# A change to a kernel

A Trainium2 kernel in Tile. Each change is traced through the code before it is run; then its result is given, and at the end why.

## The kernel

This version passes the check below.

~~~python
from contextlib import ExitStack
import numpy as np
import concourse.bass as bass
import concourse.tile as tile
from concourse import mybir
from concourse._compat import with_exitstack
from concourse.masks import make_identity
F32 = mybir.dt.float32
BF16 = mybir.dt.bfloat16
F32R = mybir.dt.float32r
AF = mybir.ActivationFunctionType
ALU = mybir.AluOpType
AX = mybir.AxisListType
PSUM = bass.MemoryType.PSUM
DRAM = bass.MemoryType.DRAM
P = 128
D = 512
H = 2048
HQ, HKV, HD = 32, 8, 16
G = HQ // HKV
SLOT = 32
W = 256
GROUP = 64
ROPE_BASE = 10000.0
LN_EPS = 1e-5
RMS_EPS = float(np.finfo(np.float32).eps)
DC = D // P
HC = H // P
@with_exitstack
def tile_macaron_block(
    ctx: ExitStack,
    tc: tile.TileContext,
    x: bass.AP,
    wq: bass.AP,
    bq: bass.AP,
    wk: bass.AP,
    bk: bass.AP,
    wv: bass.AP,
    bv: bass.AP,
    wo: bass.AP,
    bo: bass.AP,
    w_gate_up: bass.AP,
    w_proj: bass.AP,
    cos: bass.AP,
    sin: bass.AP,
    out: bass.AP,
):
    nc = tc.nc
    B, T, _ = x.shape
    NT = T // P
    NB = T // 512
    KV = HKV * HD
    const = ctx.enter_context(tc.tile_pool(name="const", bufs=1))
    xpool = ctx.enter_context(tc.tile_pool(name="xpool", bufs=(2 * NB + 1) * 4))
    small = ctx.enter_context(tc.tile_pool(name="small", bufs=4))
    ident = const.tile([P, P], F32, name="ident")
    make_identity(nc, ident)
    ident16 = const.tile([P, P], BF16, name="ident16")
    nc.vector.tensor_copy(ident16, ident)
    ones = const.tile([P, 1], F32, name="ones")
    nc.gpsimd.memset(ones, 1.0)
    mhalf = const.tile([P, 4], F32, name="mhalf")
    nc.gpsimd.memset(mhalf, -0.5)
    dram = ctx.enter_context(tc.tile_pool(name="dram", bufs=1, space=DRAM))
    d_w = dram.tile([5, P, DC, W], F32, name="d_w")
    ones_r = const.tile([P, P], F32R, name="ones_r")
    nc.vector.tensor_copy(ones_r, ones.to_broadcast([P, P]))
    d_guT = dram.tile([HC, 2, P, D], F32, name="d_guT")
    w_pT = [const.tile([P, D], F32R, name=f"w_pT{c}") for c in range(HC)]
    streamed = ctx.enter_context(tc.tile_pool(name="streamed", bufs=6))
    vs = const.tile([P, NT, HKV, SLOT], F32, name="vs")
    nc.gpsimd.memset(vs[:, :, :, HD:], 1.0)
    xt = {}
    def load_x(b, i):
        t = xpool.tile([P, D], F32, tag="x", name=f"x_{b}_{i}")
        nc.sync.dma_start(t, x[b, i * P : (i + 1) * P, :])
        xt[b, i] = t
    def gate_up_tile(name):
        return streamed.tile([P, DC, P], F32R, tag="guT", name=name)
    def ternary_weights(hc, wp, ps):
        w = wp.tile([P, 12, P], F32, tag="w", name=f"w_{hc}")
        r = slice(hc * P, (hc + 1) * P)
        ru = slice(H + hc * P, H + (hc + 1) * P)
        nc.sync.dma_start(w[:, 0:4, :], w_gate_up[r, :].rearrange("p (c k) -> p c k", k=P))
        nc.sync.dma_start(w[:, 4:8, :], w_gate_up[ru, :].rearrange("p (c k) -> p c k", k=P))
        nc.sync.dma_start(w[:, 8:12, :], w_proj[:, r].rearrange("(c p) k -> p c k", p=P))
        n = 12 * P
        ng = n // GROUP
        def sixteen(name, bufs=1):
            return wp.tile([P, n], BF16, tag=name, name=f"{name}_{hc}", bufs=bufs)
        wb = sixteen("wb", 2)
        nc.scalar.copy(wb, w.rearrange("p c k -> p (c k)"))
        mean = small.tile([P, ng], F32, tag="wmean", name=f"wmean_{hc}")
        nc.vector.tensor_reduce(
            mean, wb.rearrange("p (a k) -> p a k", k=GROUP), AX.X, ALU.add, apply_absolute_value=True
        )
        scale = small.tile([P, ng], BF16, tag="wscale", name=f"wscale_{hc}")
        nc.vector.tensor_scalar(scale, mean, 1.0 / GROUP, 1e-8, ALU.mult, ALU.max)
        wide = sixteen("wide")
        nc.scalar.copy(
            wide.rearrange("p (a k) -> p a k", k=GROUP),
            scale.unsqueeze(2).to_broadcast([P, ng, GROUP]),
        )
        bits = mybir.dt.uint16
        double = sixteen("double")
        nc.vector.tensor_scalar(double.bitcast(bits), wb.bitcast(bits), 0x7FFF, None, ALU.bitwise_and)
        nc.vector.tensor_scalar(double, double, 2.0, None, ALU.mult)
        mask = double
        nc.vector.tensor_tensor(mask, double, wide, ALU.is_gt)
        q = sixteen("wq", 2)
        nc.vector.tensor_scalar(q.bitcast(bits), wb.bitcast(bits), 0x8000, None, ALU.bitwise_and)
        nc.vector.tensor_tensor(q.bitcast(bits), q.bitcast(bits), wide.bitcast(bits), ALU.bitwise_or)
        nc.vector.tensor_tensor(q, q, wb, ALU.subtract)
        nc.vector.tensor_tensor(q, q, wb, ALU.add)
        nc.vector.tensor_tensor(q, q, mask, ALU.mult)
        w_guT = [gate_up_tile(f"guT_{hc}_{part}") for part in range(2)]
        for part in range(3):
            pt = ps.tile([P, DC, P], BF16, tag="gu", name=f"pw_{hc}_{part}")
            for c in range(DC):
                at = (part * DC + c) * P
                nc.tensor.transpose(pt[:, c, :], q[:, at : at + P], ident16)
            if part < 2:
                nc.scalar.copy(w_guT[part], pt)
                nc.sync.dma_start(
                    d_guT[hc, part], w_guT[part].rearrange("p c k -> p (c k)").bitcast(F32)
                )
            else:
                nc.scalar.copy(w_pT[hc].rearrange("p (c k) -> p c k", k=P), pt)
        return w_guT
    def attention_weights(n, wp, ps):
        src, at, r = [
            *[(wq, 0, r) for r in range(DC)],
            (wk, D, 0),
            (wv, D + KV, 0),
            *[(wo, D + 2 * KV, r) for r in range(DC)],
        ][n]
        w = wp.tile([P, D], F32, tag="wa", name=f"wa_{n}")
        nc.sync.dma_start(w, src[r * P : (r + 1) * P, :])
        pt = ps.tile([P, DC, P], F32, tag="gu", name=f"pwa_{n}")
        for c in range(DC):
            nc.tensor.transpose(pt[:, c, :], w[:, c * P : (c + 1) * P], ident)
        wT = wp.tile([P, DC, P], F32, tag="waT", name=f"waT_{n}")
        nc.scalar.copy(wT, pt)
        i, at = divmod(at + r * P, W)
        nc.sync.dma_start(d_w[i, :, :, at : at + P], wT)
    def inverse_root(dst, src, n):
        nc.gpsimd.tensor_tensor(dst, src, mhalf[:, :n], ALU.pow)
    def normal_rows(tiles, label, pool, tag, bufs=1):
        n = len(tiles)
        mv = small.tile([P, n, 2], F32, tag="mv", name=f"mv_{label}")
        for i, t in enumerate(tiles):
            st = small.tile([P, 6], F32, tag="st", name=f"st_{label}_{i}")
            nc.vector.bn_stats(st, t)
            nc.vector.bn_aggr(mv[:, i, :], st)
        var = small.tile([P, n], F32, tag="var", name=f"var_{label}")
        nc.vector.tensor_scalar(var, mv[:, :, 1], LN_EPS, None, ALU.add)
        rstd = small.tile([P, n], F32, tag="rstd", name=f"rstd_{label}")
        inverse_root(rstd, var, n)
        for i, t in enumerate(tiles):
            xn = pool.tile([P, D], F32, tag=tag, name=f"xn_{label}_{i}", bufs=bufs)
            nc.vector.tensor_scalar(
                xn, t, mv[:, i, 0:1], rstd[:, i : i + 1], ALU.subtract, ALU.mult
            )
            yield xn
    def turned(xn, label, ps, tag, dst, low=None):
        pt = ps.tile([P, DC, P], F32, tag=tag, name=f"pxn_{label}")
        for c in range(DC):
            nc.tensor.transpose(pt[:, c, :], xn[:, c * P : (c + 1) * P], ident)
        nc.scalar.copy(dst, pt)
        if low is not None:
            nc.vector.tensor_tensor(low, pt, dst.bitcast(F32), ALU.subtract)
    class FeedForward:
        AHEAD = 3
        def __init__(self, blocks, label, prepare=None, beside=None, begin=1):
            self.blocks, self.label, self.prepare, self.beside = blocks, label, prepare, beside
            self.begin = begin
            self.lag = 1 if prepare is not None else 2
            self.order = [(k, hc) for k in range(len(blocks)) for hc in range(HC)]
            self.inputs, self.pos, self.accs, self.weights = {}, {}, {}, {}
            self.later = []
            self.first = tc.tile_pool(name=f"x{label}", bufs=1, reuse_waits="tile")
            self.even = self.first.__enter__()
        def fetch(self, n, part):
            if n < len(self.order) and (self.prepare is None or self.order[n][0] > 0):
                k, hc = self.order[n]
                t = gate_up_tile(f"guT_{self.label}_{k}_{hc}_{part}")
                nc.sync.dma_start(t.rearrange("p c k -> p (c k)").bitcast(F32), d_guT[hc, part])
                self.weights.setdefault((k, hc), []).append(t)
        def tiles(self, k, some=range(4)):
            b, tb, _ = self.blocks[k]
            return [xt[b, tb * 4 + i] for i in some]
        def normalize(self, k, some, rows, ps, tag):
            if k not in self.inputs:
                pool = self.wp if k % 2 else self.even
                self.inputs[k] = [
                    pool.tile([P, DC, 512], F32R, tag=n, name=f"{n}_{self.label}_{k}", bufs=1)
                    for n in ("xT", "xL")
                ]
            xT, xL = self.inputs[k]
            label = f"{self.label}_{k}_{some[0]}"
            for i, xn in zip(some, normal_rows(self.tiles(k, some), label, rows, "xn")):
                cut = slice(i * P, (i + 1) * P)
                yield lambda: turned(xn, f"{label}_{i}", ps, tag, xT[:, :, cut], xL[:, :, cut])
        def hidden(self, k, hc):
            wp, ps, label = self.wp, self.ps, f"{self.label}_{k}_{hc}"
            gu = []
            for part in range(2):
                pg = ps.tile([P, 512], F32, tag="gu", name=f"gu_{label}_{part}")
                for c in range(DC):
                    for n, xp in enumerate(self.inputs[k]):
                        nc.tensor.matmul(
                            pg,
                            lhsT=self.weights[k, hc][part][:, c, :],
                            rhs=xp[:, c, :],
                            start=(c == 0 and n == 0),
                            stop=(c == DC - 1 and n == 1),
                        )
                gu.append(pg)
                self.fetch(self.order.index((k, hc)) + self.AHEAD, part)
            sg = wp.tile([P, 512], F32, tag="sg", name=f"sg_{label}", bufs=1)
            nc.scalar.activation(sg, gu[0], AF.Silu)
            h = wp.tile([P, 512], F32, tag="h", name=f"h_{label}")
            nc.vector.tensor_tensor(h, sg, gu[1], ALU.mult)
            if hc == 0:
                acc = wp.tile([P, 512], F32, tag="acc", name=f"acc_{label}")
                nc.gpsimd.tensor_tensor(acc, h, h, ALU.mult)
                self.accs[k] = [acc]
            else:
                acc = self.accs[k][0]
                sq = wp.tile([P, 512], F32, tag="sq", name=f"sq_{label}", bufs=1)
                nc.gpsimd.tensor_tensor(sq, h, h, ALU.mult)
                if (k, hc) == self.order[-1]:
                    self.accs[k].append(sq)
                else:
                    nc.gpsimd.tensor_tensor(acc, acc, sq, ALU.add)
            high = wp.tile([P, 512], F32R, tag="high", name=f"high_{label}", bufs=self.lag + 1)
            nc.scalar.copy(high, h)
            low = wp.tile([P, 512], F32R, tag="low", name=f"low_{label}", bufs=self.lag + 1)
            return (high, low), lambda: nc.vector.tensor_tensor(
                low, h, high.bitcast(F32), ALU.subtract
            )
        def project(self, k, hc, parts, some):
            if hc == 0 and 0 in some:
                self.pos[k] = [
                    self.ps.tile([P, D], F32, tag="po", name=f"po_{self.label}_{k}_{i}")
                    for i in range(4)
                ]
            for i in some:
                for n, h in enumerate(parts):
                    nc.tensor.matmul(
                        self.pos[k][i],
                        lhsT=h[:, i * P : (i + 1) * P],
                        rhs=w_pT[hc],
                        start=(hc == 0 and n == 0),
                        stop=(hc == HC - 1 and n == 1),
                    )
        def factors(self, k):
            label = f"{self.label}_{k}"
            pq = self.ps.tile([P, 4], F32, tag="gu", name=f"pq_{label}")
            for i in range(4):
                for n, acc in enumerate(self.accs[k]):
                    nc.tensor.matmul(
                        pq[:, i : i + 1],
                        lhsT=acc[:, i * P : (i + 1) * P],
                        rhs=ones,
                        start=(n == 0),
                        stop=(n == len(self.accs[k]) - 1),
                    )
            ms = small.tile([P, 4], F32, tag="ms", name=f"ms_{label}")
            nc.vector.tensor_scalar(ms, pq, 1.0 / H, RMS_EPS, ALU.mult, ALU.add)
            inv = small.tile([P, 4], F32, tag="inv", name=f"inv_{label}")
            inverse_root(inv, ms, 4)
            half = small.tile([P, 4], F32, tag="half", name=f"half_{label}")
            nc.vector.tensor_scalar(half, inv, 0.5, None, ALU.mult)
            return half
        def end(self, k, half):
            b, tb, which = self.blocks[k]
            new = waiting.pop(0) if which == "z" and waiting else None
            for i, t in enumerate(self.tiles(k)):
                nc.vector.scalar_tensor_tensor(
                    t, self.pos[k][i], half[:, i : i + 1], t, ALU.mult, ALU.add
                )
                if which == "z":
                    at = (tb * 4 + i) * P
                    nc.sync.dma_start(out[b, at : at + P, :], t)
                    if new is not None:
                        nb, ntb = new
                        self.later.append((2 + i, lambda i=i: load_x(nb, ntb * 4 + i)))
        def run(self):
            with tc.tile_pool(name=f"f{self.label}", bufs=2, reuse_waits="tile") as wp, tc.tile_pool(
                name=f"fp{self.label}", bufs=4, space=PSUM, reuse_waits="tile"
            ) as ps:
                self.wp, self.ps = wp, ps
                if 0 not in self.inputs:
                    for turn in self.normalize(0, [0, 1, 2, 3], wp, ps, "gu"):
                        turn()
                if self.prepare is not None:
                    self.chunks()
                else:
                    with tc.manual_schedule():
                        if self.beside is not None:
                            places.slow = True
                        self.chunks()
                        if self.beside is not None:
                            places.slow = False
                            places.rest()
            self.first.__exit__(None, None, None)
        def chunks(self):
            last = len(self.order) - 1
            due = []
            for n, (k, hc) in enumerate(self.order):
                if self.beside is not None:
                    places.piece()
                if self.prepare is not None:
                    made = self.prepare(k, hc, self.ps)
                    if made is not None:
                        self.weights[k, hc] = made
                parts, rest = self.hidden(k, hc)
                due.append((k, hc, parts))
                behind = due.pop(0) if len(due) > self.lag else None
                if behind is not None:
                    self.project(*behind, [0, 1])
                if self.beside is not None:
                    self.beside(self.ps, (n - self.begin) / (last - 1 - self.begin))
                if behind is not None:
                    self.project(*behind, [2, 3])
                    if behind[1] == HC - 1:
                        self.end(behind[0], self.factors(behind[0]))
                rest()
                if k + 1 < len(self.blocks) and 4 <= hc < 12 and hc % 2 == 0:
                    for turn in self.normalize(k + 1, [hc // 2 - 2], self.wp, self.ps, "gu"):
                        self.later.append((hc + 1, turn))
                for step in [step for step in self.later if step[0] == hc]:
                    self.later.remove(step)
                    step[1]()
            for i in range(4):
                for behind in due:
                    self.project(*behind, [i])
                if i == 1:
                    half = self.factors(k)
            self.end(k, half)
            if self.beside is not None:
                self.beside(self.ps, 1.0)
            for _, step in self.later:
                step()
    class Places:
        def __init__(self, pool):
            self.pool, self.order = pool, []
            self.issued, self.allowed, self.over, self.at = 0, 0, set(), {}
            self.pieces, self.slow = [], False
        def load(self, upto=None):
            if upto is not None:
                self.allowed = max(self.allowed, self.order.index(upto) + 1)
            while self.issued < self.allowed:
                n = self.issued
                if n >= 4 and self.order[n - 4] not in self.over:
                    return
                key = self.order[n]
                name = "_".join(map(str, key))
                tiles = [
                    self.pool.tile([P, T], F32R, tag=t, name=f"{t}_{name}") for t in ("p0", "p1", "p2")
                ]
                self.at[key] = tiles
                self.issued += 1
                self.pieces += LOADERS[key[0]](key, tiles)
                if not self.slow:
                    self.rest()
        def piece(self):
            if self.pieces:
                self.pieces.pop(0)()
        def rest(self):
            while self.pieces:
                self.piece()
        def done(self, key):
            self.over.add(key)
            self.load()
    def load_heads(key, tiles):
        _, b, g = key
        q, k = at[b].d_q, at[b].d_k
        sources = [q[g * G * HD : (g + 1) * G * HD].rearrange("m r t -> (m r) t")]
        for part in range(2):
            keys = k[part, g * HD : (g + 1) * HD].rearrange("d r t -> (d r) t")
            sources.append(keys.unsqueeze(0).to_broadcast([G, 2 * HD, T]))
        return [
            lambda t=t, src=src: nc.sync.dma_start(t.bitcast(F32), src)
            for t, src in zip(tiles, sources)
        ]
    def load_weights(n):
        def load(key, tiles):
            pieces = [
                lambda t=t, i=i: nc.sync.dma_start(
                    t.bitcast(F32), d_w[i].rearrange("p c k -> p (c k)")
                )
                for t, i in zip(tiles, range(*n))
            ]
            def tables():
                t = tiles[2].bitcast(F32)
                for src, at, m in ((bq, 0, D), (bk, D, KV), (bv, D + KV, KV)):
                    nc.sync.dma_start(t[:, at : at + m], src.partition_broadcast(P))
                for src, at in ((cos, D + 2 * KV), (sin, D + 2 * KV + NT * HD)):
                    nc.sync.dma_start(t[:, at : at + NT * HD], src.rearrange("p i d -> p (i d)"))
            return pieces + ([tables] if n[0] == 3 and key[1] < B else [])
        return load
    LOADERS = {
        "m": load_heads,
        "s": load_heads,
        "in": load_weights((0, 3)),
        "out": load_weights((3, 5)),
        "t1": lambda key, tiles: [],
        "t2": lambda key, tiles: [],
    }
    def attention_input_output(new, old, then):
        n_in = B if new is None else new.b
        with tc.tile_pool(name=f"ai{n_in}", bufs=1, reuse_waits="tile") as wp, tc.tile_pool(
            name=f"aip{n_in}", bufs=1, space=PSUM, reuse_waits="tile"
        ) as ps:
            put = old.project_out(wp, ps, 2 if new is not None else 6) if old is not None else None
            def follow(i):
                if i == 0:
                    for n in range(then.AHEAD):
                        for part in range(2):
                            then.fetch(n, part)
                for turn in then.normalize(0, [i], wp, ps, "pt"):
                    turn()
            if new is None:
                for i in range(6):
                    put(i, range(DC - 1))
                while old.after:
                    old.after.pop(0)()
                for i in range(NT):
                    put(i, range(DC - 1, DC) if i < 6 else range(DC))
                    if 2 <= i < 6:
                        follow(i - 2)
            else:
                steps = new.project_in(wp, ps)
                for n, step in enumerate(steps):
                    step()
                    if put is not None:
                        if 1 <= n < 3:
                            old.after.pop(0)()
                        for i in {3: (0, 1), 4: (2, 3), 8: (4,)}.get(n, ()):
                            put(i, range(DC))
                    if 5 <= n < 9:
                        follow(n - 5)
                places.done(("in", n_in))
                places.load(("m", n_in, 0))
                if put is not None:
                    for i in range(5, NT):
                        put(i, range(DC))
            for kind in ("out", "t1", "t2"):
                if new is not None or kind == "out":
                    places.done((kind, n_in))
    class Attention:
        STEPS = NB * NT
        ITEMS = NT * 2
        FIRST = 3
        EARLY = (2 * ITEMS + 10) * G
        def __init__(self, b):
            self.b = b
            self.d_q = dram.tile([D, 2, T], F32, tag="d_q", name=f"d_q_{b}", bufs=2)
            self.d_k = dram.tile([2, KV, 2, T], F32, tag="d_k", name=f"d_k_{b}", bufs=2)
            self.d_o = dram.tile([HQ, 2, HD, T], F32, tag="d_o", name=f"d_o_{b}", bufs=2)
            self.aT, self.after, self.when = {}, [], 0
            self.counts, self.turns = [0] * G, [0] * HKV
            self.pm, self.mT, self.mrows = {}, {}, {}
            self.early_rows = None
            self.turning = []
        def project_in(self, wp, ps):
            b = self.b
            w_in, aux = places.at["in", b], places.at["out", b][2].bitcast(F32)
            temporary = [t.bitcast(F32) for k in ("t1", "t2") for t in places.at[k, b]]
            b_qkv = aux[:, : D + 2 * KV]
            cos_sb, sin_sb = (
                aux[:, at : at + NT * HD].rearrange("p (i d) -> p i d", d=HD)
                for at in (D + 2 * KV, D + 2 * KV + NT * HD)
            )
            NH = HQ + HKV
            hh = HD // 2
            xTs, rotated = {}, {}
            def normalize(i):
                xTs[i] = wp.tile([P, DC, P], F32, tag="axT", name=f"axT_{b}_{i}", bufs=2)
                rows = self.early_rows if i == 0 else None
                if rows is None:
                    (rows,) = normal_rows([xt[b, i]], f"a_{b}_{i}", wp, "xn")
                turned(rows, f"a_{b}_{i}", ps, "pt", xTs[i])
            def project(i):
                pq = ps.tile([P, D], F32, tag="pq", name=f"pq_{b}_{i}")
                pkv = ps.tile([P, 2 * KV], F32, tag="pkv", name=f"pkv_{b}_{i}")
                for pd, w in zip((pq[:, :W], pq[:, W:], pkv), w_in):
                    for c in range(DC):
                        nc.tensor.matmul(
                            pd,
                            lhsT=xTs[i][:, c, :],
                            rhs=w.bitcast(F32)[:, c * W : (c + 1) * W],
                            start=(c == 0),
                            stop=(c == DC - 1),
                        )
                qkf, rotf, qcf, qrf = (
                    temporary[n][:, : NH * HD] for n in (i % 2, 2, 3, 4 + i % 2)
                )
                qk, rot, qc, qr = (
                    t.rearrange("p (h d) -> p h d", d=HD) for t in (qkf, rotf, qcf, qrf)
                )
                nc.vector.tensor_tensor(qkf[:, :D], pq, b_qkv[:, :D], ALU.add)
                nc.vector.tensor_tensor(qkf[:, D:], pkv[:, :KV], b_qkv[:, D : D + KV], ALU.add)
                nc.vector.tensor_tensor(
                    vs[:, i, :, :HD],
                    pkv[:, KV:].rearrange("p (h d) -> p h d", d=HD),
                    b_qkv[:, D + KV :].rearrange("p (h d) -> p h d", d=HD),
                    ALU.add,
                )
                c_all = cos_sb[:, i, :].unsqueeze(1).to_broadcast([P, NH, HD])
                s_lo = sin_sb[:, i, :hh].unsqueeze(1).to_broadcast([P, NH, hh])
                s_hi = sin_sb[:, i, hh:].unsqueeze(1).to_broadcast([P, NH, hh])
                nc.gpsimd.tensor_tensor(rot[:, :, :hh], qk[:, :, hh:], s_lo, ALU.mult)
                nc.gpsimd.tensor_tensor(rot[:, :, hh:], qk[:, :, :hh], s_hi, ALU.mult)
                nc.vector.tensor_tensor(qc, qk, c_all, ALU.mult)
                nc.vector.tensor_tensor(qr, qc, rot, ALU.add)
                rotated[i] = qrf
            def turn(i):
                qr = rotated.pop(i)
                at = slice(i * P, (i + 1) * P)
                pt = ps.tile([P, DC, P], F32, tag="pqT", name=f"pqT_{b}_{i}")
                pk = ps.tile([P, P], F32, tag="pkT", name=f"pkT_{b}_{i}")
                for c in range(DC):
                    nc.tensor.transpose(pt[:, c, :], qr[:, c * P : (c + 1) * P], ident)
                nc.tensor.transpose(pk, qr[:, D:], ident)
                high = wp.tile([P, DC + 1, P], F32R, tag="high", name=f"qh_{b}_{i}")
                low = wp.tile([P, DC + 1, P], F32R, tag="low", name=f"ql_{b}_{i}")
                for n, src in ((slice(0, DC), pt), (DC, pk)):
                    nc.scalar.copy(high[:, n], src)
                    nc.vector.tensor_tensor(low[:, n], src, high[:, n].bitcast(F32), ALU.subtract)
                for part, t in enumerate((high, low)):
                    nc.sync.dma_start(
                        self.d_q[:, part, at].rearrange("(c p) t -> p c t", p=P),
                        t[:, :DC, :].bitcast(F32),
                    )
                    for r in range(2):
                        nc.sync.dma_start(self.d_k[part, :, r, at], t[:, DC, :].bitcast(F32))
            def step(i):
                if i < NT:
                    normalize(i)
                if 1 <= i <= NT:
                    project(i - 1)
                if i >= 2:
                    turn(i - 2)
            return [lambda i=i: step(i) for i in range(NT + 2)]
        def divide(self, c, wp):
            b, at = self.b, slice(c * 8, (c + 1) * 8)
            n = 8 * T // P
            narrow = wp.tile([P, n], F32, tag="den", name=f"den_{b}_{c}", bufs=2)
            den = self.d_o[at, 1, 0, :]
            nc.sync.dma_start(narrow, den.rearrange("h (a t) -> h a t", t=n))
            d_r = dram.tile([8, T], F32, tag="d_r", name=f"d_r_{b}_{c}", bufs=2)
            a = wp.tile([P, T], F32, tag="aT", name=f"aT_{b}_{c}", bufs=DC)
            nc.sync.dma_start(a, self.d_o[at, 0])
            def invert():
                nc.vector.reciprocal(narrow, narrow)
                nc.sync.dma_start(d_r.rearrange("h (a t) -> h a t", t=n), narrow)
            def multiply():
                rec = wp.tile([P, T], F32, tag="rec", name=f"rec_{b}_{c}", bufs=1)
                nc.sync.dma_start(rec, d_r.unsqueeze(1).to_broadcast([8, HD, T]))
                nc.gpsimd.tensor_tensor(a, a, rec, ALU.mult)
                self.aT[c] = a
            self.after += [invert, multiply]
        def project_out(self, wp, ps, bufs):
            b = self.b
            w_out = [t.bitcast(F32) for t in places.at["out", b + 1][:2]]
            b_o = wp.tile([P, D], F32, tag="bo", name=f"bo_{b}")
            nc.sync.dma_start(b_o, bo.partition_broadcast(P))
            pas = {}
            def put(i, chunks):
                if 0 in chunks:
                    pas[i] = ps.tile([P, D], F32, tag="pa", name=f"pa_{b}_{i}", bufs=bufs)
                for n, w in enumerate(w_out):
                    for c in chunks:
                        product = nc.tensor.matmul(
                            pas[i][:, n * W : (n + 1) * W],
                            lhsT=self.aT[c][:, i * P : (i + 1) * P],
                            rhs=w[:, c * W : (c + 1) * W],
                            start=(n == 0 and c == 0),
                            stop=(n == 1 and c == DC - 1),
                        )
                        if c == chunks[0] and n == 0:
                            tc.keep_in_program_order(product)
                if DC - 1 in chunks:
                    ao = wp.tile([P, D], F32, tag="ao", name=f"ao_{b}_{i}")
                    nc.vector.tensor_tensor(ao, pas[i], b_o, ALU.add)
                    nc.gpsimd.tensor_tensor(xt[b, i], xt[b, i], ao, ALU.add)
            return put
        def maxima(self, j, ps, bufs, passes):
            g, n = divmod(self.counts[j], self.ITEMS)
            self.counts[j] += 1
            i, half = divmod(n, 2)
            q, *k = places.at["m", self.b, g]
            if g not in self.pm:
                self.pm[g] = ring.tile([P, NT, G, 2], F32, tag="pm", name=f"pm_{self.b}_{g}")
            pm = self.pm[g]
            tag = "sm" if bufs < 4 else "gu"
            s = ps.tile([P, 512], F32, tag=tag, name=f"sm_{self.b}_{g}_{j}_{n}", bufs=bufs)
            at = slice(j * SLOT, (j + 1) * SLOT)
            def step(part):
                if part < 2:
                    nc.tensor.matmul(
                        s,
                        lhsT=q[at, i * P : (i + 1) * P],
                        rhs=k[part][at, half * 512 : (half + 1) * 512],
                        start=(part == 0),
                        stop=(part == 1),
                    )
            def end():
                nc.vector.tensor_reduce(pm[:, i, j, half : half + 1], s, AX.X, ALU.max)
                self.turns[g] += 1
                if self.turns[g] == G * self.ITEMS:
                    self.subtract_maxima(g, ps, bufs)
                    places.done(("m", self.b, g))
            passes.append(step)
            return end
        def subtract_maxima(self, g, ps, bufs):
            b = self.b
            m = small.tile([P, NT, G], F32, tag="m", name=f"m_{b}_{g}", bufs=2)
            nc.vector.tensor_reduce(m, self.pm[g], AX.X, ALU.max, negate=True)
            mst = small.tile([P, G, 2, NT], F32, tag="mst", name=f"mst_{b}_{g}", bufs=2)
            by_head = m.rearrange("p i j -> p j i")
            nc.vector.tensor_copy(mst[:, :, 0, :].bitcast(F32R), by_head)
            nc.vector.tensor_tensor(
                mst[:, :, 1, :].bitcast(F32R), by_head, mst[:, :, 0, :], ALU.subtract
            )
            rows = G * 2 * NT
            tag = "sm" if bufs < 4 else "gu"
            def turn():
                pt = ps.tile([P, 512], F32, tag=tag, name=f"pmT_{b}_{g}", bufs=bufs)
                nc.tensor.transpose(pt[:rows, :P], mst.rearrange("p j r i -> p (j r i)"), ident)
                mrow = small.tile([rows, P], F32R, tag="mrow", name=f"mrow_{b}_{g}", bufs=2)
                nc.vector.tensor_copy(mrow, pt[:rows, :P])
                self.mT[g] = dram.tile([rows, P], F32, tag="d_m", name=f"d_m_{b}_{g}", bufs=HKV)
                nc.sync.dma_start(self.mT[g], mrow.bitcast(F32))
                if g == 0:
                    self.maxima_in(g, ring, 1)
            self.turning.append(turn)
        def maxima_in(self, g, wp, bufs):
            t = wp.tile([P, T], F32R, tag="mT", name=f"mT_{self.b}_{g}", bufs=bufs)
            flat = self.mT[g].rearrange("(j r i) t -> j r (i t)", j=G, r=2)
            for j in range(G):
                nc.sync.dma_start(t[j * SLOT : j * SLOT + 2, :].bitcast(F32), flat[j])
            self.mrows[g] = t
        def early(self, ps, share):
            for at, kind, g in (
                (0.0, "m", 1),
                (0.3, "m", 2),
                (0.5, "s", 0),
                (0.7, "m", self.FIRST),
                (0.8, "s", 1),
            ):
                if share >= at:
                    places.load((kind, self.b, g))
            if self.turning:
                self.turning.pop(0)()
            if sum(self.counts) + G <= min(share, 1.0) * self.EARLY:
                passes, ends = [], []
                for e in range(G):
                    ends.append(self.maxima(sum(self.counts) % G, ps, 4, passes))
                together(passes, ends)
        def heads(self, keep):
            b = self.b
            with tc.tile_pool(name=f"ac{b}", bufs=2, reuse_waits="tile") as wp, tc.tile_pool(
                name=f"acp{b}", bufs=1, space=PSUM, reuse_waits="tile"
            ) as ps, tc.manual_schedule():
                self.run(keep, wp, ps)
        def run(self, keep, wp, ps):
            b = self.b
            o = None
            def scores(g, qh, kc, pair, passes):
                name = f"{b}_{g}_{qh}_{kc}_{pair}"
                s = ps.tile([P, 2, 512], F32, tag="s", name=f"s_{name}", bufs=2)
                keys, queries = slice(kc * P, (kc + 1) * P), slice(qh * 512, (qh + 1) * 512)
                q, *k = places.at["s", b, g]
                def step(part):
                    for e in range(2):
                        r = (2 * pair + e) * SLOT
                        at = slice(r, r + (SLOT if part < 2 else 2))
                        nc.tensor.matmul(
                            s[:, e, :],
                            lhsT=k[part][at, keys] if part < 2 else ones_r[at, :],
                            rhs=(q if part < 2 else self.mrows[g])[at, queries],
                            start=(part == 0),
                            stop=(part == 2),
                        )
                w = wp.tile([P, 2, 512], F32, tag="e", name=f"e_{name}", bufs=4)
                def end():
                    nc.scalar.activation(w, s, AF.Exp, scale=1.0 / HD**0.5)
                passes.append(step)
                return w, end
            def weigh(g, qh, kc, es):
                nonlocal o
                if kc == 0:
                    o = ps.tile([P, 512], F32, tag="o", name=f"o_{b}_{g}_{qh}")
                for j in range(G):
                    nc.tensor.matmul(
                        o[j * SLOT : (j + 1) * SLOT, :],
                        lhsT=vs[:, kc, g, :],
                        rhs=es[j // 2][:, j % 2, :],
                        start=(kc == 0),
                        stop=(kc == NT - 1),
                    )
                if kc == NT - 1:
                    oT = wp.tile([P, 512], F32, tag="oT", name=f"oT_{b}_{g}_{qh}")
                    nc.scalar.copy(oT, o)
                    nc.sync.dma_start(
                        self.d_o[g * G : (g + 1) * G, :, :, qh * 512 : (qh + 1) * 512].rearrange(
                            "j r d t -> (j r d) t"
                        ),
                        oT,
                    )
                    if qh == NB - 1 and g % 2 == 1:
                        self.divide(g // 2, keep)
                        self.when = n
            pattern = [(0, (2, 3), (0,)), (1, (0, 1), (2,)), (0, (2, 3), (1,)), (1, (0, 1), (3,))]
            more = (0, 5, 10, 15)
            late = None
            places.load(("t2", b + 1) if b + 1 < B else ("out", B))
            for n in range(HKV * self.STEPS):
                g, qh, kc = n // self.STEPS, n // NT % NB, n % NT
                if n % self.STEPS == 4 and g > 0:
                    places.done(("s", b, g - 1))
                if n % self.STEPS > 0 and g + 1 < HKV and g + 1 in self.mT and g + 1 not in self.mrows:
                    self.maxima_in(g + 1, wp, 2)
                if self.after and n in (self.when + 7, self.when + 12):
                    self.after.pop(0)()
                if n == HKV * self.STEPS - 8 and b + 1 < B:
                    (at[b + 1].early_rows,) = normal_rows(
                        [xt[b + 1, 0]], f"a_{b + 1}_0", keep, "rec"
                    )
                turn = self.turning.pop(0) if self.turning else None
                first, *sides = pattern[n % 4]
                if n % 16 in more:
                    sides[1] = (2 * first, 2 * first + 1)
                es = {}
                for pair, heads in zip((first, 1 - first), sides):
                    passes, beside = [], []
                    es[pair], end = scores(g, qh, kc, pair, passes)
                    ends = [end]
                    for j in heads:
                        if self.counts[j] < HKV * self.ITEMS:
                            ends.append(self.maxima(j, ps, 3, beside))
                    together(passes, ends, beside, late=pair != first)
                if late is not None:
                    weigh(*late)
                if turn is not None:
                    turn()
                late = g, qh, kc, es
            weigh(*late)
            places.done(("s", b, HKV - 2))
            places.done(("s", b, HKV - 1))
    def together(passes, ends, beside=(), late=False):
        for part in range(3):
            for step in passes:
                step(part)
            for step in beside:
                if part >= late:
                    step(part - late)
        for end in ends:
            end()
    waiting = [(b, tb) for b in range(B) for tb in range(NB)]
    for _ in range(2 * NB + 1):
        b, tb = waiting.pop(0)
        for i in range(4):
            load_x(b, tb * 4 + i)
    with tc.tile_pool(name="wstage", bufs=2) as stage:
        def prepare(k, hc, ps):
            if k == 0:
                return ternary_weights(hc, stage, ps)
            if 2 <= hc < 12:
                attention_weights(hc - 2, stage, ps)
        FeedForward([(0, tb, "a") for tb in range(NB)], "0a", prepare=prepare).run()
    ring = ctx.enter_context(tc.tile_pool(name="ring", bufs=4, side="right"))
    places = Places(ring)
    at = [Attention(b) for b in range(B)]
    for b in range(B):
        places.order += [(kind, b) for kind in ("in", "out", "t1", "t2")]
        places.order += [("m", b, 0), ("m", b, 1), ("m", b, 2), ("s", b, 0)]
        for g in range(Attention.FIRST, HKV):
            places.order += [("m", b, g), ("s", b, g - Attention.FIRST + 1)]
        places.order += [("s", b, g) for g in range(HKV - Attention.FIRST + 1, HKV)]
    places.order.append(("out", B))
    a, z = ([(b, tb, which) for b in range(B) for tb in range(NB)] for which in "az")
    a = a[NB:]
    blocks = []
    for b in range(B):
        n = 2 * NB - 1
        late = [t for t in z if t[0] < b][:n]
        need = [t for t in a if t[0] <= b + 1]
        late = late[: n - len(need)]
        early = a[: n - len(late)]
        a, z = a[len(early) :], z[len(late) :]
        blocks.append(late + early)
    blocks.append(z)
    def stage(b):
        return FeedForward(
            blocks[b],
            f"{b}",
            beside=at[b].early if b < B else None,
            begin=1 if b > 0 else 4,
        )
    places.load(("t2", 0))
    then = stage(0)
    attention_input_output(at[0], None, then)
    for b in range(B):
        then.run()
        with tc.tile_pool(name=f"out{b}", bufs=1, side="right", reuse_waits="tile") as keep:
            at[b].heads(keep)
            then = stage(b + 1)
            attention_input_output(at[b + 1] if b + 1 < B else None, at[b], then)
    then.run()
def rope_tables(t):
    f = np.float32
    inv = f(1.0) / f(ROPE_BASE) ** (np.arange(0, HD, 2, dtype=f) / f(HD))
    ang = np.arange(t, dtype=f)[:, None] * inv[None, :].astype(f)
    c, s = np.cos(ang), np.sin(ang)
    tables = np.concatenate([c, c], 1), np.concatenate([-s, s], 1)
    return [
        np.ascontiguousarray(a.astype(f).reshape(t // P, P, HD).transpose(1, 0, 2)) for a in tables
    ]
_INS = [
    "L0_attn_x",
    "L0_attn_Wq",
    "L0_attn_bq",
    "L0_attn_Wk",
    "L0_attn_bk",
    "L0_attn_Wv",
    "L0_attn_bv",
    "L0_attn_Wo",
    "L0_attn_bo",
    "L0_ffn_w_gate_up",
    "L0_ffn_w_proj",
]
def kernel(**inputs):
    import concourse.bacc as bacc
    from concourse.bass_utils import run_bass_kernel_spmd as run
    nc = bacc.Bacc("TRN2", target_bir_lowering=False, num_devices=1)
    arrays = {f"in_{n}_dram": np.ascontiguousarray(inputs[n]) for n in _INS}
    shape = arrays["in_L0_attn_x_dram"].shape
    arrays["cos_dram"], arrays["sin_dram"] = rope_tables(shape[1])
    args = [
        nc.dram_tensor(n, a.shape, mybir.dt.from_np(a.dtype), kind="ExternalInput").ap()
        for n, a in arrays.items()
    ]
    args.append(nc.dram_tensor("out_0_dram", shape, F32, kind="ExternalOutput").ap())
    with tile.TileContext(nc) as tc:
        tile_macaron_block(tc, *args)
    r = run(nc, [arrays], core_ids=[0])
    return r.results[0]["out_0_dram"]
~~~

## The check

Each version is built for the chip and then run in the instruction-level simulator with its race detector on. The run must end, and the outputs must be finite and agree with the reference within bounds. A version can fail by a data race, a semaphore race, a deadlock, NaN or inf, wrong values, a read of memory that it has not written, or a refusal by the build. The simulator fills memory that was never written with NaN and refuses most reads of bytes that still belong to an earlier tile. Tile gives a tile its slot at its first write; tiles of one tag take their slots in the order in which the code first writes them, while other ready work may be reordered; a deadlock over slots is found when the kernel is built. The race detector takes semaphore waits and drains, with what follows from them, as order. Queue order serves between TensorE's matmuls and transposes, except in the row-tile case below; on another engine it does not order a compute instruction's write after an earlier compute instruction's read, whatever the distance. It also counts as data races, when nothing orders them, two engines on one PSUM bank and 32-partition quadrant, reads included; two matmuls from different row tiles of one tiling mode into one bank and quadrant; and two Pool instructions in which different Q7 cores both read or both write the same 16 partitions, the cores being counted from each operand's start partition. A wait on an engine's compute instruction covers its earlier compute instructions. Most reads of SBUF or PSUM bytes last written under another tensor's name are refused, padding included.

## Change 1, to the kernel above

~~~diff
--- before.py
+++ after.py
@@ -65,9 +65,10 @@
     d_w = dram.tile([5, P, DC, W], F32, name="d_w")
     ones_r = const.tile([P, P], F32R, name="ones_r")
     nc.vector.tensor_copy(ones_r, ones.to_broadcast([P, P]))
-    d_guT = dram.tile([HC, 2, P, D], F32, name="d_guT")
+    d_guT = dram.tile([HC, 2, P, D], BF16, name="d_guT")
     w_pT = [const.tile([P, D], F32R, name=f"w_pT{c}") for c in range(HC)]
     streamed = ctx.enter_context(tc.tile_pool(name="streamed", bufs=6))
+    widened = ctx.enter_context(tc.tile_pool(name="widened", bufs=3))
     vs = const.tile([P, NT, HKV, SLOT], F32, name="vs")
     nc.gpsimd.memset(vs[:, :, :, HD:], 1.0)
     xt = {}
@@ -75,8 +76,12 @@
         t = xpool.tile([P, D], F32, tag="x", name=f"x_{b}_{i}")
         nc.sync.dma_start(t, x[b, i * P : (i + 1) * P, :])
         xt[b, i] = t
-    def gate_up_tile(name):
-        return streamed.tile([P, DC, P], F32R, tag="guT", name=name)
+    def narrow_tile(name):
+        return streamed.tile([P, DC, P], BF16, tag="g16", name=name)
+    def widen(t, name):
+        w = widened.tile([P, DC, P], F32R, tag="guT", name=name)
+        nc.scalar.copy(w, t)
+        return w
     def ternary_weights(hc, wp, ps):
         w = wp.tile([P, 12, P], F32, tag="w", name=f"w_{hc}")
         r = slice(hc * P, (hc + 1) * P)
@@ -113,17 +118,17 @@
         nc.vector.tensor_tensor(q, q, wb, ALU.subtract)
         nc.vector.tensor_tensor(q, q, wb, ALU.add)
         nc.vector.tensor_tensor(q, q, mask, ALU.mult)
-        w_guT = [gate_up_tile(f"guT_{hc}_{part}") for part in range(2)]
+        w_guT = []
         for part in range(3):
             pt = ps.tile([P, DC, P], BF16, tag="gu", name=f"pw_{hc}_{part}")
             for c in range(DC):
                 at = (part * DC + c) * P
                 nc.tensor.transpose(pt[:, c, :], q[:, at : at + P], ident16)
             if part < 2:
-                nc.scalar.copy(w_guT[part], pt)
-                nc.sync.dma_start(
-                    d_guT[hc, part], w_guT[part].rearrange("p c k -> p (c k)").bitcast(F32)
-                )
+                w16 = wp.tile([P, DC, P], BF16, tag="w16", name=f"w16_{hc}_{part}", bufs=2)
+                nc.scalar.copy(w16, pt)
+                nc.sync.dma_start(d_guT[hc, part], w16.rearrange("p c k -> p (c k)"))
+                w_guT.append(widen(w16, f"guT_{hc}_{part}"))
             else:
                 nc.scalar.copy(w_pT[hc].rearrange("p (c k) -> p c k", k=P), pt)
         return w_guT
@@ -177,15 +182,23 @@
             self.lag = 1 if prepare is not None else 2
             self.order = [(k, hc) for k in range(len(blocks)) for hc in range(HC)]
             self.inputs, self.pos, self.accs, self.weights = {}, {}, {}, {}
+            self.narrow = {}
             self.later = []
             self.first = tc.tile_pool(name=f"x{label}", bufs=1, reuse_waits="tile")
             self.even = self.first.__enter__()
+        def fetched(self, n):
+            return n < len(self.order) and (self.prepare is None or self.order[n][0] > 0)
         def fetch(self, n, part):
-            if n < len(self.order) and (self.prepare is None or self.order[n][0] > 0):
+            if self.fetched(n):
                 k, hc = self.order[n]
-                t = gate_up_tile(f"guT_{self.label}_{k}_{hc}_{part}")
-                nc.sync.dma_start(t.rearrange("p c k -> p (c k)").bitcast(F32), d_guT[hc, part])
-                self.weights.setdefault((k, hc), []).append(t)
+                t = self.narrow[n, part] = narrow_tile(f"g16_{self.label}_{k}_{hc}_{part}")
+                nc.sync.dma_start(t.rearrange("p c k -> p (c k)"), d_guT[hc, part])
+        def widen(self, n, part):
+            if self.fetched(n):
+                k, hc = self.order[n]
+                w = widen(self.narrow.pop((n, part)), f"guT_{self.label}_{k}_{hc}_{part}")
+                self.weights.setdefault((k, hc), []).append(w)
+            self.fetch(n + self.AHEAD, part)
         def tiles(self, k, some=range(4)):
             b, tb, _ = self.blocks[k]
             return [xt[b, tb * 4 + i] for i in some]
@@ -203,22 +216,24 @@
                 yield lambda: turned(xn, f"{label}_{i}", ps, tag, xT[:, :, cut], xL[:, :, cut])
         def hidden(self, k, hc):
             wp, ps, label = self.wp, self.ps, f"{self.label}_{k}_{hc}"
+            n = self.order.index((k, hc))
             gu = []
             for part in range(2):
+                self.widen(n + 1, part)
                 pg = ps.tile([P, 512], F32, tag="gu", name=f"gu_{label}_{part}")
                 for c in range(DC):
-                    for n, xp in enumerate(self.inputs[k]):
+                    for low, xp in enumerate(self.inputs[k]):
                         nc.tensor.matmul(
                             pg,
                             lhsT=self.weights[k, hc][part][:, c, :],
                             rhs=xp[:, c, :],
-                            start=(c == 0 and n == 0),
-                            stop=(c == DC - 1 and n == 1),
+                            start=(c == 0 and low == 0),
+                            stop=(c == DC - 1 and low == 1),
                         )
                 gu.append(pg)
-                self.fetch(self.order.index((k, hc)) + self.AHEAD, part)
-            sg = wp.tile([P, 512], F32, tag="sg", name=f"sg_{label}", bufs=1)
-            nc.scalar.activation(sg, gu[0], AF.Silu)
+                if part == 0:
+                    sg = wp.tile([P, 512], F32, tag="sg", name=f"sg_{label}", bufs=1)
+                    nc.scalar.activation(sg, pg, AF.Silu)
             h = wp.tile([P, 512], F32, tag="h", name=f"h_{label}")
             nc.vector.tensor_tensor(h, sg, gu[1], ALU.mult)
             if hc == 0:
@@ -422,6 +437,9 @@
                             then.fetch(n, part)
                 for turn in then.normalize(0, [i], wp, ps, "pt"):
                     turn()
+                if i == 3:
+                    for part in range(2):
+                        then.widen(0, part)
             if new is None:
                 for i in range(6):
                     put(i, range(DC - 1))
@@ -453,8 +471,10 @@
     class Attention:
         STEPS = NB * NT
         ITEMS = NT * 2
+        TOTAL = HKV * ITEMS * G
+        READY = (HKV - 1) * STEPS - 4
         FIRST = 3
-        EARLY = (2 * ITEMS + 10) * G
+        EARLY = (3 * ITEMS - 1) * G
         def __init__(self, b):
             self.b = b
             self.d_q = dram.tile([D, 2, T], F32, tag="d_q", name=f"d_q_{b}", bufs=2)
@@ -733,7 +753,7 @@
                     )
                 turn = self.turning.pop(0) if self.turning else None
                 first, *sides = pattern[n % 4]
-                if n % 16 in more:
+                if n % 16 in more and self.TOTAL - sum(self.counts) > 3 * (self.READY - n):
                     sides[1] = (2 * first, 2 * first + 1)
                 es = {}
                 for pair, heads in zip((first, 1 - first), sides):
~~~

### Trace

1. The diff, hunk by hunk.
- `d_guT` becomes BF16. `streamed` (6 bufs) will hold tag "g16", [128,4,128] BF16. New pool `widened` (3 bufs) holds tag "guT" in F32R.
- `narrow_tile` and `widen` (an ACT copy) replace `gate_up_tile`.
- `ternary_weights`: new tag "w16" (2 bufs), DMA of `w16`, then `widen`.
- FeedForward: dict `narrow`, method `fetched`, `fetch` into narrow tiles, method `widen`, which also fetches `n + AHEAD`.
- `hidden`: `widen(n + 1, part)` before each part, loop name `low`, Silu after part 0.
- `follow(3)`: `then.widen(0, part)`.
- Attention: `TOTAL`, `READY`, `EARLY` 42\*4 -> 47\*4; the `more` steps gain a condition.

2. Space. 6\*2048 = 12288 B before; now 6\*1024 + 3\*2048 = 12288 B. The only growth is `w16`, 2048 B, inside `stage`. Total there: const about 42.3 KB, xpool 40960, streamed and widened 12288, small about 3 KB, the x pool 16384, the f pool 38912, stage 40960. That is about 195,000 B against roughly 208 KiB usable (the Trainium skill's SBUF page). The ring opens after `stage` closes. It fits with some 17 KB over.

3. Legality and names. `nc.scalar.copy(w16, pt)` reads bf16 PSUM and writes SBUF, allowed for ScalarE. `nc.scalar.copy(w, t)` is bf16 SBUF to F32R. Both DMAs are BF16 to BF16, so no cast is asked of the sync queue. Inside method `widen`, the bare name `widen(...)` resolves to the enclosing function, since class scope is not seen from a method. In `hidden`, loop variable `low` is rebound to the tile before the lambda runs. Does bf16 lose value? `q` is already BF16 and `pt` is BF16, so widening returns the same numbers.

4. Indices in block "0a" (T = 1024, NB = 2, 32 entries). n=0: `widen(1)` finds `fetched` false, and `fetch(4)` does nothing. n=12 fetches 16, n=13 fetches 17, n=14 fetches 18. n=15: `widen(16, part)` pops (16, part), present, and fetches 19. At n=16 `prepare` returns None, so `weights[1, 0]` stays. n=31: 32 and 35 are out of range. `d_guT[0..15]` was written from `w16` before these reads, and Tile tracks the DRAM tile.

5. Later stages. `follow(0)` fetches 0,1,2 in both parts, filling six slots. `follow(3)` widens (0,0), freeing its slot for (3,0), then (0,1) for (3,1). n=0 widens 1 and fetches 4; n=47 does nothing. With `new is None`, `follow(i - 2)` for i=2..5 still reaches 3.

6. Could three "guT" slots lock? Writes go (0,0) s0, (0,1) s1, (1,0) s2, (1,1) s0. (1,1) needs the part 0 matmuls of n=0, written before it. (n+1,0) needs (n-1,1), read in the previous `hidden`. In block 0, (hc+1,0) takes the free slot and (hc+1,1) waits on (hc,0), read by `hidden(hc)`. At n=15 the same holds for (16,1) and (15,0). Under `manual_schedule`, ACT runs widen, Silu, widen, copy; each waits on earlier code only. The fetch of (n+4, part) reuses the slot of (n+1, part), just widened. No cycle.

7. Silu now runs while part 1 matmuls are going. `gu[0]` and `gu[1]` are different "gu" tiles, each a whole 2 KiB bank, so no collision. `sg` with one buffer waits for the earlier `h` product, already written.

8. EARLY = 188. How many stages have three blocks? B=4 gives three for b=0..3; B=2 or 3 would leave a shorter stage in which the passing pace could not finish g=7 by n=112, and B=1 leaves stage 0 without a block. So 48 trips. Each `early` call adds at most 4. b=0, begin 4: trips 5..46 give 168, trip 47 gives 172, the final call 176, so 44 per j. b>0, begin 1: trips 2..46 give 180, then 184, 188: 47 per j. g=2 needs 48, so it never completes in `early`, and no `turn` is left holding the closed PSUM pool.

9. Loads in `early` for b=0: m1 allowed at n=4, its three pieces issued at 5..7, first read at n=21. m2 allowed at n=17, pieces by 20, first read at n=37. m0 is over at n=20, m1 at n=36. m3 allowed at n=34, s1 at 38; `places.rest()` flushes before `heads`. For b>0, j=0 reaches g=3 at n=1 of `heads`; `at["m", b, 3]` exists and its DMAs are already written.

10. The throttle. TOTAL = 8\*16\*4 = 512, READY = 7\*16-4 = 108. b>0: remaining 324 = 3\*108, so the condition is false at n=0 and stays false while items remain. A period of four steps gives each j three items; 27 periods give 81, and 47+81 = 128 exactly after n=107. b=0: remaining 336, slack 12; twelve extras through n=47, rotating j = 1,3,0,2, so three each: 44+81+3 = 128 after n=107. Does g=7 arrive in time? `subtract_maxima` at n=107, `turn` at 108 makes `mT[7]`, `maxima_in` at 109 (109%16=13), scores at 112. It closes with three steps left.

11. Intermediate g for b>0: g=3,4,5,6 complete near n = 23, 44, 66, 87, against scores at 48, 64, 80, 96. Ring order: m4 needs m2 over (n=1), read near 23. m5 follows s2 (s0 over at n=20) and m3 (23), read near 44. m6 needs s1 over (36) and m4 (44), read near 65. m7 needs s2 (52) and m5 (66), read near 87. s5 needs s3 (68), used at 80; s6 needs m6 (87), used at 96; s7 needs s4 (84), used at 112. The next "in" needs m7 (107), used after `heads`. No key is missing. `mT` with two buffers: `mrows[7]` takes the slot of `mrows[5]`, whose last read was n=95.

12. Weighing: neither a fault nor an open race was met. The riskiest new access is `widen(n + 1, 1)` into the slot of (n,0), closed by the part 0 matmuls written before it. The tightest count is g=7 at n=107, closed by `maxima_in` at 109 before the scores at 112. The forecast is that the version passes.

Verdict before the run: it passes the check (chance of passing: 88 in 100).

### Result

The version passed the check. It also gave the right result on a Trainium2 chip.

## Why change 1 passed

A near version deadlocked:

~~~text
DeadlockException: Deadlock detected!
Tile wa_2_1875 (needed by I-1876, InstDMACopy from kernel.py::143) is waiting for a slot of tag 'wa' of pool 'wstage' (bufs=2); all of that tag's slots are held by wa_0_1765, wa_1_1820.
Tile g16_15_0_1591 (needed by I-1592, InstTensorCopy from kernel.py::129) is waiting for a slot of tag 'g16' of pool 'streamed' (bufs=6); all of that tag's slots are held by g16_0a_1_0_0_1345, g16_0a_1_0_1_1358, g16_0a_1_1_0_1434, g16_0a_1_1_1_1447, g16_0a_1_2_0_1523, g16_0a_1_2_1_1536.
If the tiles on a line above must be live at the same time, raise bufs= for their tag or give some of them another tag.
  line 869, in kernel: with tile.TileContext(nc) as tc:
~~~

From that version to this one:

~~~diff
--- before.py
+++ after.py
@@ -126,5 +126,5 @@
                 nc.tensor.transpose(pt[:, c, :], q[:, at : at + P], ident16)
             if part < 2:
-                w16 = narrow_tile(f"g16_{hc}_{part}")
+                w16 = wp.tile([P, DC, P], BF16, tag="w16", name=f"w16_{hc}_{part}", bufs=2)
                 nc.scalar.copy(w16, pt)
                 nc.sync.dma_start(d_guT[hc, part], w16.rearrange("p c k -> p (c k)"))
~~~

The easiest place to break was the gate/up staging at the end of the first block of "0a". In `hidden`, `self.widen(n + 1, part)` also calls `fetch(n + self.AHEAD, part)` with its own `n`, which is one more than that of `hidden`, so trip n fetches entry n + 4. So n=12, 13 and 14 fetch entries 16, 17 and 18 in both parts, and these fill all six "g16" slots. The first is freed only by `widen(16, 0)`, which is written in `hidden` at n=15, after `prepare` for hc=15.

The near version took `w16` from `narrow_tile`, so `prepare` at hc=15 needed a seventh "g16" slot. Its message names exactly this: `g16_15_0` waits while `g16_0a_1_0_0` to `g16_0a_1_2_1` hold the tag. The `wa_2` line is likely a consequence.

The version that passes writes `w16 = wp.tile([P, DC, P], BF16, tag="w16", ..., bufs=2)`. Its slots are released by its own DMA and by the `widen` that follows at once, so no prefetched tile can block it.

The deciding rule comes from the check's terms and the message: tiles of one tag get slots in written order, and a slot is freed only when its holder's readers are done.

The trace in hindsight. The forecast was right. Steps 4 to 6 come closest to deciding it: step 4 counts the fetches of 16, 17 and 18 correctly, and step 6 closes the three "guT" slots. Neither asks whether `prepare` at hc=13 to 15 needs a slot of the filled "g16" tag, nor names the separate "w16" tag as the line that avoids it, so the central risk is closed only in part. The throttle counts (188, 324, 47+81=128, and 44+3+81=128) recount correctly. Step 8's choice of B=4 and the T=1024 of step 4 rest on shapes that are not printed. The pass settles the doubts about slots, the ring order and the arrival of `mT[7]` on this input.

To carry over. When a prefetch tag shares its pool slots with tiles made by a preparation step, count the prefetched tiles live at the last preparation trips, and, where they leave too few slots for the preparation's own tiles, check that their release is not written after the preparation's own request.
